# A change to a kernel

A Trainium2 kernel in raw Bass. Each change is traced through the code before it is run; then its result is given, and at the end why.

## The inputs

From the reference program:

~~~python
kernel_name = 'mk_prb_d1_jaxref_r8_7519e2'
~~~

The reference program's inputs, by name, type and shape:

~~~text
L0_attn_x: float32 [4, 1024, 128]
L0_attn_rby: float32 [3]
L0_attn_Wq: float32 [128, 128]
L0_attn_bq: float32 [128]
L0_attn_Wk: float32 [128, 128]
L0_attn_bk: float32 [128]
L0_attn_Wv: float32 [128, 128]
L0_attn_bv: float32 [128]
L0_attn_Wo: float32 [128, 128]
L0_attn_bo: float32 [128]
L0_attn_ln_gamma: float32 [128]
L0_attn_ln_beta: float32 [128]
L0_ffn_gate_w: float32 [128, 8]
L0_ffn_gate_b: float32 [8]
L0_ffn_w1: float32 [8, 128, 512]
L0_ffn_b1: float32 [8, 512]
L0_ffn_w2: float32 [8, 512, 128]
L0_ffn_b2: float32 [8, 128]
~~~

## The kernel

This version passes the check below. Parts that the changes do not touch are left out, as marked.

~~~python
from contextlib import ExitStack
import concourse.bass as bass
from concourse import mybir
F32 = mybir.dt.float32
BF16 = mybir.dt.bfloat16
F32R = mybir.dt.float32r
ALU = mybir.AluOpType
ACT = mybir.ActivationFunctionType
AX_X = mybir.AxisListType.X
P = 128
B, S, D = 4, 1024, 128
H, DK = 16, 8
NT = S // P
E, F = 8, 512
FT = F // P
CH = 512
NC = S // CH
U = 4
NG = H // U
NU = B * NG
NW = NU * NC
PARTS = 3
PROD = PARTS * PARTS * DK
KR = 96
KR2 = KR + PARTS
RING = 4
HALF = 2 * S
ITEMS = 16
LEAD = 3
PI = 3.14159265358979
PI_DOWN = 3.1415925
TILES = E * FT
CHUNKS = B * NC
LAG = 2
PARTS_STORES = PARTS * NG * 16
TAIL_STEPS = 16
ORDER = "0I1P23TI"
TENSION = abs(1.0 - 1.0)
PHASE = 0.1
EPS_ADAPTIVE = 0.1 * 1.2246467991473532e-16
ROUND = 1.5 * 2.0 ** 23
TWO_PI_HI = 6.28125
TWO_PI_LO = 6.283185307179586 - 6.28125
class Chain:
    def __init__(self, eng, sem):
        self.eng, self.sem, self.n, self.base, self.outer = eng, sem, 0, 0, []
    def done(self, ins):
        ins.then_inc(self.sem, 1)
        self.n += 1
    def settle(self):
        self.eng.wait_ge(self.sem, self.base + self.n)
    def link(self, ins):
        self.done(ins)
        self.settle()
    def turn(self, i, per_turn):
        self.outer.append((self.base, self.n, per_turn))
        self.base = self.base + i * per_turn
    def end_turns(self, turns):
        self.base, start, per_turn = self.outer.pop()
        assert self.n - start == per_turn, (self.n - start, per_turn)
        self.n = start + turns * per_turn
def row(vec, n=P):
    return vec.partition_broadcast(n)
def build(nc, x, rby, wqT, bq, wkT, bk, wvT, bv, woT, bo, gamma, beta, gate_w, gate_b, w1, b1T, w2, b2T,
          ident_in, freq, pos, rank_in, out):
    with ExitStack() as whole:
        def sb(ctx, name, shape, dt=F32):
            return ctx.enter_context(nc.sbuf_tensor(name, shape, dt))
        def sem(name):
            return whole.enter_context(nc.semaphore(name))
        qk_parts = nc.dram_tensor("qk_parts", (2, NU, PARTS, DK, U, S), BF16, kind="Internal").ap()
        mask_rows = nc.dram_tensor("mask_rows", (B, E, S), BF16, kind="Internal").ap()
        xp_rows = nc.dram_tensor("xp_rows", (B, S, D), F32, kind="Internal").ap()
        attn_sums = nc.dram_tensor("attn_sums", (2, B, P, S), F32, kind="Internal").ap()
        bank = whole.enter_context(nc.psum_tensor("bank", [P, 8, CH], F32))
        X = sb(whole, "X", [P, B * NT, D])
        V = sb(whole, "V", [P, B * NT, D])
# ... lines 78 to 149 left out
        max_ready = sem("max_ready")
        max_turned = sem("max_turned")
        maxT_ready = sem("maxT_ready")
        maxT_parts = sem("maxT_parts")
# ... lines 154 to 157 left out
        av_done = sem("av_done")
        sums_out = sem("sums_out")
        sums_stored = sem("sums_stored")
# ... lines 161 to 175 left out
        def two_banks(i):
            return bank[:, i:i + 2, :].rearrange("p c s -> p (c s)")
        with ExitStack() as experts:
# ... lines 179 to 184 left out
            XTH = sb(experts, "XTH", [P, B * S], F32R)
            XTL = sb(experts, "XTL", [P, B * S], F32R)
            with ExitStack() as one:
# ... lines 188 to 215 left out
                def tiles(t, b):
                    return t[:, bass.ds(b * NT, NT), :]
                def spread(t):
                    return t.unsqueeze(2).to_broadcast([P, NT, E])
                ranks = order[:].unsqueeze(1).to_broadcast([P, NT, E])
                with nc.Block() as block:
                    @block.sync
                    def _(sp):
                        xv = x.rearrange("b (t p) d -> p (b t) d", p=P)
                        for b in range(B):
                            sp.dma_start(X[:, b * NT:(b + 1) * NT, :], xv[:, b * NT:(b + 1) * NT, :]).then_inc(x_in[b], 16)
                        for dst, src in ((ident[:], ident_in), (gw[:], gate_w), (wq[:], wqT), (wk[:], wkT), (wv[:], wvT)):
                            sp.dma_start(dst, src).then_inc(weights_in, 16)
                        for dst, src in ((B1[:], b1T), (B2[:], b2T), (wo[:], woT)):
                            sp.dma_start(dst, src).then_inc(late_in, 16)
                        def move(b, first=False):
                            if not first:
                                sp.wait_ge(low_ready, 2 * b)
                            pair = bass.ds(b * (E // B), E // B)
                            sp.dma_start(raw[:, 0], w1[pair].rearrange("e d f -> d e f")).then_inc(experts_in, 16)
                            for i in range(E // B):
                                sp.dma_start(raw[:, 1, i, :].rearrange("p (t d) -> p t d", d=D),
                                             w2[bass.ds(b * (E // B) + i, 1)].rearrange(
                                                 "o (t p) d -> p (o t) d", p=P)).then_inc(experts_in, 16)
                            sp.wait_ge(xp_ready, b + 1)
                            sp.dma_start(xp_rows[bass.ds(b, 1)].rearrange("o (t p) d -> p (o t) d", p=P),
                                         xs[:]).then_inc(xp_stored, 16)
                            sp.wait_ge(maskT_ready, b + 1)
                            sp.dma_start(mask_rows[bass.ds(b, 1)].rearrange("o e s -> (o e) s"),
                                         maskT[:]).then_inc(mask_stored, 16)
                            for m, ready, stored in ((0, q_parts, q_stored), (1, k_parts, k_stored)):
                                sp.wait_ge(ready, b + 1)
                                for n in range(PARTS):
                                    for g in range(NG):
                                        rows = slice(g * U * DK, (g + 1) * U * DK)
                                        sp.dma_start(qk_parts[m, bass.ds(b * NG + g, 1), n].rearrange(
                                            "o d u s -> u (o d) s"), parts[rows, m, n, :]).then_inc(stored, 16)
                        move(0, first=True)
                        with sp.Fori(1, B) as b:
                            move(b)
                        sp.wait_ge(late_in, 3 * 16)
                        sp.wait_ge(xp_stored, B * 16)
                        sp.wait_ge(mask_stored, B * 16)
                        sp.wait_ge(q_stored, B * PARTS_STORES)
                        sp.wait_ge(k_stored, B * PARTS_STORES)
                    @block.scalar
                    def _(act):
# ... lines 263 to 273 left out
                        nc.scalar.activation(std, var, ACT.Sqrt).then_inc(std_ready, 1)
                        def front(b, first=False):
                            if not first:
                                act.wait_ge(gate_ready, b)
                                act.wait_ge(xn_split, b)
                            act.wait_ge(xn_turned, b + 1)
                            nc.scalar.copy(xnT[:], two_banks(0)).then_inc(xnT_ready, 1)
                            nc.scalar.copy(XTH[:, bass.ds(b * S, S)], two_banks(0)).then_inc(xnT_ready, 1)
                            act.wait_ge(xp_turned, b + 1)
                            nc.scalar.copy(xpT[:], two_banks(2)).then_inc(xpT_ready, 1)
                            act.wait_ge(prob_in, b + 1)
                            nc.scalar.activation(gate[:, 2], gate[:, 1], ACT.Exp).then_inc(prob_exp, 1)
# ... lines 286 to 301 left out
                            act.wait_ge(q_rest, b + 1)
                            nc.scalar.copy(parts[:, 0, 1, :], q32[:]).then_inc(q_second, 1)
                            act.wait_ge(k_rest, b + 1)
                            nc.scalar.copy(parts[:, 1, 1, :], k32[:]).then_inc(k_second, 1)
                            if not first:
                                act.wait_ge(mask_stored, b * 16)
                            act.wait_ge(mask_turned, b + 1)
                            nc.scalar.copy(maskT[:], bank[0:E, 6:8, :].rearrange("p c s -> p (c s)")).then_inc(maskT_ready, 1)
                            if not first:
                                act.wait_ge(low_ready, 2 * b)
                            act.wait_ge(experts_in, b * (3 * 16) + 3 * 16)
                            pair = bass.ds(b * (E // B), E // B)
                            nc.scalar.copy(W1H[:, pair, :], raw[:, 0]).then_inc(high_ready, 1)
                            nc.scalar.copy(W2H[:, pair, :], raw[:, 1]).then_inc(high_ready, 1)
                        front(0, first=True)
                        with act.Fori(1, B) as b:
                            front(b)
                    @block.vector
                    def _(dve):
# ... lines 321 to 368 left out
                        ch.link(v.reciprocal(rstd, rstd))
                        def normalise(b, first=False):
                            if not first:
                                dve.wait_ge(xn_turned, b)
# ... lines 373 to 379 left out
                        GATE_STEPS = 16
                        def front(b, ahead=True):
                            dve.wait_ge(xnT_ready, 2 * b + 2)
                            v.tensor_tensor(XTL[:, bass.ds(b * S, S)], xnT[:], XTH[:, bass.ds(b * S, S)].bitcast(F32),
# ... lines 384 to 421 left out
                    @block.gpsimd
                    def _(pool):
                        tt = nc.gpsimd.tensor_tensor
                        def encode(b, first=False):
                            pool.wait_ge(xn_ready, b + 1)
                            if not first:
                                pool.wait_ge(xp_turned, b)
                                pool.wait_ge(xp_stored, b * 16)
                            tt(xs[:], xc[:], pe_[:], ALU.add).then_inc(xp_ready, 1)
                        def front(b, ahead=True):
                            pool.wait_ge(k_read, 2 * b + 2)
                            tt(k32[:], k32[:], parts[:, 1, 0, :], ALU.subtract).then_inc(k_rest, 1)
                            if ahead:
                                encode(b + 1)
                            pool.wait_ge(k_second, b + 1)
                            tt(parts[:, 1, 2, :], k32[:], parts[:, 1, 1, :], ALU.subtract).then_inc(k_parts, 1)
                            pool.wait_ge(high_ready, 2 * b + 2)
                            pair = bass.ds(b * (E // B), E // B)
                            tt(W1L[:, pair, :], raw[:, 0], W1H[:, pair, :].bitcast(F32),
                               ALU.subtract).then_inc(low_ready, 1)
                            tt(W2L[:, pair, :], raw[:, 1], W2H[:, pair, :].bitcast(F32),
                               ALU.subtract).then_inc(low_ready, 1)
                        pool.wait_ge(pe_ready, 1)
                        encode(0, first=True)
                        with pool.Fori(0, B - 1) as b:
                            front(b)
                        front(B - 1, ahead=False)
                    @block.tensor
                    def _(pe):
                        mm, turned = nc.tensor.matmul, nc.tensor.transpose
                        pe.wait_ge(weights_in, 5 * 16)
                        def front(b, first=False):
                            if not first:
                                pe.wait_ge(k_read, 2 * b)
                            pe.wait_ge(xn_ready, b + 1)
                            for t in range(NT):
                                last = turned(bank[:, t // 4, (t % 4) * P:(t % 4 + 1) * P], xc[:, t, :], ident[:])
                            last.then_inc(xn_turned, 1)
                            if not first:
                                pe.wait_ge(v_read, b)
                            pe.wait_ge(xp_ready, b + 1)
                            for t in range(NT):
                                last = turned(bank[:, 2 + t // 4, (t % 4) * P:(t % 4 + 1) * P], xs[:, t, :], ident[:])
                            last.then_inc(xp_turned, 1)
                            if not first:
                                pe.wait_ge(maskT_ready, b)
                            pe.wait_ge(xnT_ready, 2 * b + 2)
                            for t in range(NT):
                                last = mm(bank[:, 7, t * E:(t + 1) * E], xnT[:, t * P:(t + 1) * P], gw[:], start=True, stop=True)
                            last.then_inc(gate_ready, 1)
                            pe.wait_ge(xpT_ready, b + 1)
                            for c in range(NC):
                                last = mm(bank[:, 4 + c, :], wq[:], xpT[:, c * CH:(c + 1) * CH], start=True, stop=True)
                            last.then_inc(q_ready, 1)
                            for c in range(NC):
                                last = mm(bank[:, c, :], wk[:], xpT[:, c * CH:(c + 1) * CH], start=True, stop=True)
                            last.then_inc(k_ready, 1)
                            for t in range(NT):
                                last = mm(bank[:, 2 + t // 4, (t % 4) * P:(t % 4 + 1) * P], xpT[:, t * P:(t + 1) * P], wv[:],
                                          start=True, stop=True)
                            last.then_inc(v_ready, 1)
                            pe.wait_ge(mask_ready, b + 1)
                            for t in range(NT):
                                last = turned(bank[0:E, 6 + t // 4, (t % 4) * P:(t % 4 + 1) * P], mask[:, t, :], ident[:])
                            last.then_inc(mask_turned, 1)
                        front(0, first=True)
                        with pe.Fori(1, B) as b:
                            front(b)
            HIDDEN = (0, 1, 6, 7)
            CREDIT_SPLIT, CREDIT_USED, CREDIT_RELU, CREDIT_SUM, CREDIT_BASE = 2, 4, 8, 2, 1
            with ExitStack() as one:
                mask_all = sb(one, "mask_all", [P, 2, E, CH], BF16)
                hid = sb(one, "hid", [P, 2, CH])
                HH = sb(one, "HH", [P, FT, CH], F32R)
                HL = sb(one, "HL", [P, FT, CH], F32R)
                masked = sb(one, "masked", [P, 2, CH])
                acc = sb(one, "acc", [P, CH])
                with nc.Block() as block:
                    @block.sync
                    def _(sp):
                        def load_mask(c):
                            b, half = c >> 1, c & 1
                            if not isinstance(c, int):
                                b = b & (B - 1)
                                sp.compute_val(b)
                                sp.compute_val(half)
                                sp.wait_ge(mask_spread, c * 16)
                                sp.wait_ge(sum_read, (c - 1) * E + CREDIT_SUM)
                            elif c:
                                sp.wait_ge(mask_spread, c * 16)
                            sp.dma_start(mask_all[:, bass.ds(half, 1)].rearrange("p o e s -> p (o e) s"),
                                         mask_rows[bass.ds(b, 1), :, bass.ds(half * CH, CH)].rearrange(
                                             "o e s -> (o e) s").partition_broadcast(P)).then_inc(mask_spread, 16)
                        load_mask(0)
                        load_mask(1)
                        with sp.Fori(2, CHUNKS) as c:
                            load_mask(c)
                        sp.wait_ge(mask_spread, CHUNKS * 16)
                    @block.scalar
                    def _(act):
                        with act.Fori(0, CHUNKS) as c:
                            for j in range(TILES):
                                e, t, n = j // FT, j % FT, c * TILES + j
                                act.wait_ge(hid_ready, n + 1)
                                act.wait_ge(hid_split, n - 1 + CREDIT_SPLIT)
                                act.wait_ge(hid_used, n - 3 + CREDIT_USED)
                                nc.scalar.activation(hid[:, j % 2, :], bank[:, HIDDEN[t], :], ACT.Relu,
                                                     bias=B1[:, e, t:t + 1]).then_inc(hid_relu, 1)
                                nc.scalar.activation(HH[:, t, :], bank[:, HIDDEN[t], :], ACT.Relu,
                                                     bias=B1[:, e, t:t + 1]).then_inc(hid_relu, 1)
                    @block.vector
                    def _(dve):
                        v = nc.vector
                        v.memset(masked[:, 0, 0:1], 0.0).then_inc(hid_split, CREDIT_SPLIT)
                        v.memset(masked[:, 0, 1:2], 0.0).then_inc(hid_used, CREDIT_USED)
                        v.memset(masked[:, 0, 2:3], 0.0).then_inc(hid_relu, CREDIT_RELU)
                        v.memset(masked[:, 0, 3:4], 0.0).then_inc(sum_read, CREDIT_SUM)
                        v.memset(masked[:, 0, 4:5], 0.0).then_inc(base_ready, CREDIT_BASE)
                        def split(c, j):
                            n = c * TILES + j
                            dve.wait_ge(hid_relu, 2 * n + 2 + CREDIT_RELU)
                            v.tensor_tensor(HL[:, j % FT, :], hid[:, j % 2, :], HH[:, j % FT, :].bitcast(F32),
                                            ALU.subtract).then_inc(hid_split, 1)
                        def take(c, e, first=False):
                            n = c * E + e
                            dve.wait_ge(hid_used, n * FT + FT + CREDIT_USED)
                            if e == 0:
                                dve.wait_ge(mask_spread, c * 16 + 16)
                                if not first:
                                    dve.wait_ge(acc_turned, c)
                            dst = acc[:] if e == 0 else masked[:, e % 2, :]
                            v.scalar_tensor_tensor(dst, bank[:, 2 + e % 2, :], B2[:, e:e + 1],
                                                   mask_all[:, bass.ds(c & 1, 1), e, :].rearrange("p o s -> p (o s)"),
                                                   ALU.add, ALU.mult).then_inc(sum_read, 1)
                        def add(c, e):
                            dve.wait_ge(sum_read, c * E + e + 1 + CREDIT_SUM)
                            if e > 1:
                                dve.wait_ge(acc_ready, c * (E - 1) + e - 1)
                            v.tensor_tensor(acc[:], acc[:], masked[:, e % 2, :], ALU.add).then_inc(acc_ready, 1)
                        def give(c):
                            dve.wait_ge(acc_turned, c + 1)
                            xt = X[:, bass.ds(c * (NT // NC), NT // NC), :]
                            v.tensor_tensor(xt, xt, bank[:, 5, :].rearrange("p (t d) -> p t d", d=D),
                                            ALU.add).then_inc(base_ready, 1)
                        def chunk(c, first=False):
                            for j in range(TILES):
                                e = j // FT
                                split(c, j)
                                if j % FT == 2 and e:
                                    take(c, e - 1, first)
                                if j % FT == 3 and e > 1:
                                    add(c, e - 1)
                                if not first and j == 2:
                                    take(c - 1, E - 1)
                                if not first and j == 3:
                                    add(c - 1, E - 1)
                                if not first and j == 7:
                                    give(c - 1)
                        dve.wait_ge(beta_added, B)
                        chunk(0, first=True)
                        with dve.Fori(1, CHUNKS) as c:
                            chunk(c)
                        take(CHUNKS - 1, E - 1)
                        add(CHUNKS - 1, E - 1)
                        give(CHUNKS - 1)
                    @block.gpsimd
                    def _(pool):
                        for b in range(B):
                            xt = X[:, b * NT:(b + 1) * NT, :]
                            nc.gpsimd.tensor_tensor(xt, xt, beta_row[:].unsqueeze(1).to_broadcast([P, NT, D]),
                                                    ALU.add).then_inc(beta_added, 1)
                    @block.tensor
                    def _(pe):
                        mm, turned = nc.tensor.matmul, nc.tensor.transpose
                        def first_weights(c, j):
                            e, t, n = j // FT, j % FT, c * TILES + j
                            pe.wait_ge(hid_relu, 2 * (n - 3) + CREDIT_RELU)
                            dst, cols, at = bank[:, HIDDEN[t], :], slice(t * P, (t + 1) * P), bass.ds(c * CH, CH)
                            mm(dst, W1H[:, e, cols], XTH[:, at], start=True, stop=False)
                            mm(dst, W1H[:, e, cols], XTL[:, at], start=False, stop=False)
                            mm(dst, W1L[:, e, cols], XTH[:, at], start=False, stop=True).then_inc(hid_ready, 1)
                        def second_weights(c, j):
                            e, t = j // FT, j % FT
                            if t == 0:
                                pe.wait_ge(sum_read, c * E + e - 1 + CREDIT_SUM)
                            pe.wait_ge(hid_split, c * TILES + j + 1 + CREDIT_SPLIT)
                            dst, cols = bank[:, 2 + e % 2, :], slice(t * P, (t + 1) * P)
                            mm(dst, W2H[:, e, cols], HH[:, t, :], start=(t == 0), stop=False)
                            mm(dst, W2H[:, e, cols], HL[:, t, :], start=False, stop=False)
                            last = mm(dst, W2L[:, e, cols], HH[:, t, :], start=False, stop=(t == FT - 1))
                            last.then_inc(hid_used, 1)
                        def turn(c):
                            pe.wait_ge(acc_ready, c * (E - 1) + E - 1)
                            pe.wait_ge(base_ready, c + CREDIT_BASE)
                            for t in range(NT // NC):
                                last = turned(bank[:, 5, t * P:(t + 1) * P], acc[:, t * P:(t + 1) * P], ident[:])
                            last.then_inc(acc_turned, 1)
                        def chunk(c, first=False):
                            for j in range(TILES):
                                first_weights(c, j)
                                if j >= LAG:
                                    second_weights(c, j - LAG)
                                elif not first:
                                    second_weights(c - 1, TILES + j - LAG)
                                if j == 5 and not first:
                                    turn(c - 1)
                        chunk(0, first=True)
                        with pe.Fori(1, CHUNKS) as c:
                            chunk(c)
                        second_weights(CHUNKS - 1, TILES - 2)
                        second_weights(CHUNKS - 1, TILES - 1)
                        turn(CHUNKS - 1)
        STEPS = NT
        WIDE = (4, 5, 0, 1)
        CREDIT_AV, CREDIT_EXP, CREDIT_ITEM, CREDIT_PAIR = STEPS, 2, 2, 1
        CREDIT_MAX, CREDIT_SUMS = PARTS * 16, 2 * U * 16
        UC = U * S
        LOADS = 2 * PARTS
        CREDIT_UNIT = LOADS * 16
        with ExitStack() as two:
            QS = sb(two, "QS", [KR2, RING * UC], BF16)
            KS = sb(two, "KS", [KR2, RING * UC], BF16)
            probs = sb(two, "probs", [P, 2, U, CH])
            VS = sb(two, "VS", [P, STEPS, U, 32])
            row_max = sb(two, "row_max", [P, ITEMS])
            neg_max = sb(two, "neg_max", [P, ITEMS])
            maxT = sb(two, "maxT", [ITEMS, P])
            zeros = sb(two, "zeros", [ITEMS, P])
            max_rest = sb(two, "max_rest", [ITEMS, P])
            max_parts = sb(two, "max_parts", [ITEMS, PARTS, P], BF16)
            sums = sb(two, "sums", [P, 2, CH])
            blank = sb(two, "blank", [KR - PROD, S], BF16)
            one_row = sb(two, "one_row", [PARTS, S], BF16)
            with nc.Block() as block:
                @block.sync
                def _(sp):
                    def ahead(*values):
                        for value in values:
                            if not isinstance(value, int):
                                sp.compute_val(value)
                    def load_unit(u):
                        slot = u & (RING - 1)
                        ahead(slot)
                        cols = bass.ds(slot * UC, UC)
                        sp.wait_ge(unit_in, u * (LOADS * 16) + CREDIT_UNIT)
                        for i in range(PARTS):
                            rows = slice(i * PARTS * DK, (i + 1) * PARTS * DK)
                            sp.dma_start(KS[rows, cols], qk_parts[1, bass.ds(u, 1)].rearrange(
                                "o n d u s -> (o n d) (u s)")).then_inc(unit_in, 16)
                            q = qk_parts[0, bass.ds(u, 1), i].rearrange("o d u s -> (o d) (u s)")
                            sp.dma_start(QS[rows, cols], q.unsqueeze(0).to_broadcast([PARTS, DK, UC])).then_inc(unit_in, 16)
                    def load_max(v):
                        slot = v & (2 * RING - 1)
                        ahead(slot)
                        sp.wait_ge(maxT_parts, v + 2)
                        sp.wait_ge(max_in, v * (PARTS * 16) + CREDIT_MAX)
                        for n in range(PARTS):
                            sp.dma_start(QS[KR + n:KR + n + 1, bass.ds(slot * HALF, HALF)],
                                         max_parts[:, n, :]).then_inc(max_in, 16)
                    def store_sums(w):
                        b, g, c = (w >> 3) & (B - 1), (w >> 1) & (NG - 1), w & (NC - 1)
                        ahead(b, g, c)
                        sp.wait_ge(sums_out, w + 1 + CREDIT_PAIR)
                        sp.wait_ge(sums_stored, w * (U * 16) + CREDIT_SUMS)
                        for u in range(U):
                            dst = attn_sums[:, bass.ds(b, 1), bass.ds(g * (U * DK) + u * DK, DK), bass.ds(c * CH, CH)]
                            sp.dma_start(dst.rearrange("m o d q -> (m o) d q"),
                                         sums[32 * u:32 * u + 2 * DK, bass.ds(c, 1), :]).then_inc(sums_stored, 16)
                    with sp.Fori(0, RING) as u:
                        load_unit(u)
                    with sp.Fori(0, LEAD) as v:
                        load_max(v)
                    load_max(LEAD)
                    with sp.Fori(0, NU - RING) as u:
                        store_sums(2 * u)
                        load_max(2 * u + (LEAD + 1))
                        store_sums(2 * u + 1)
                        ahead((u + RING) & (RING - 1))
                        sp.wait_ge(av_done, u * (NC * STEPS) + (NC * STEPS + CREDIT_AV))
                        load_unit(u + RING)
                        load_max(2 * u + (LEAD + 2))
                    with sp.Fori(2 * (NU - RING), NW - LEAD - 1) as w:
                        store_sums(w)
                        load_max(w + (LEAD + 1))
                    with sp.Fori(NW - LEAD - 1, NW) as w:
                        store_sums(w)
                    sp.wait_ge(sums_stored, NW * (U * 16) + CREDIT_SUMS)
                @block.tensor
                def _(pe):
                    mm = nc.tensor.matmul
                    def max_item(i, v):
                        if i == 0:
                            pe.wait_ge(unit_in, (v >> 1) * (LOADS * 16) + (LOADS * 16 + CREDIT_UNIT))
                        pe.wait_ge(item_read, v * ITEMS + (i - 1 + CREDIT_ITEM))
                        head, tile = i // NT, i % NT
                        at = (v & 7) * HALF + head * S
                        for c in range(NC):
                            last = mm(bank[:, 2 * (i % 2) + c, :], QS[0:KR, bass.ds(at + tile * P, P)],
                                      KS[0:KR, bass.ds(at + c * CH, CH)], start=True, stop=True)
                        last.then_inc(item_ready, 1)
                    def turn_max(v):
                        pe.wait_ge(max_ready, v + 1)
                        nc.tensor.transpose(bank[0:ITEMS, 7, 0:P], neg_max[:], ident[:]).then_inc(max_turned, 1)
                    def logits(w, t, u, wide=False, after_narrow=False):
                        if t == 0 and u == 0:
                            pe.wait_ge(max_in, (w >> 1) * (2 * PARTS * 16) + (2 * PARTS * 16 + CREDIT_MAX))
                        back = U if wide and not (after_narrow and t == 0) else 2
                        pe.wait_ge(exp_out, w * (STEPS * U) + (t * U + u + 1 - back + CREDIT_EXP))
                        at = ((w >> 1) & (RING - 1)) * UC + u * S
                        mm(bank[:, WIDE[u] if wide else 4 + u % 2, :], KS[:, bass.ds(at + t * P, P)],
                           QS[:, bass.ds(at + (w & 1) * CH, CH)], start=True, stop=True).then_inc(logits_ready, 1)
                    def product(w, t):
                        if t == 0:
                            pe.wait_ge(sums_out, w + CREDIT_PAIR)
                        pe.wait_ge(v_staged, (w >> 1) * STEPS + (t + 1))
                        pe.wait_ge(exp_out, w * (STEPS * U) + (t * U + U + CREDIT_EXP))
                        for u in range(U):
                            last = mm(bank[32 * u:32 * u + 32, 6, :], VS[:, t, u, :], probs[:, t % 2, u, :],
                                      start=(t == 0), stop=(t == STEPS - 1))
                        last.then_inc(av_done, 1)
                    def pair(w, items=True, turn=True, before=True):
                        wide = dict(wide=not items, after_narrow=turn)
                        if not items and turn:
                            pe.wait_ge(item_read, NW * ITEMS + CREDIT_ITEM)
                        for t in range(STEPS):
                            k = 0
                            for what in (ORDER if items else "01P2T3"):
                                if what in "0123":
                                    logits(w, t, int(what), **wide)
                                elif what == "I":
                                    max_item(2 * t + k, w + LEAD)
                                    k += 1
                                elif what == "P" and t:
                                    product(w, t - 1)
                                elif what == "P" and before:
                                    product(w - 1, STEPS - 1)
                                elif what == "T" and turn and t == 1:
                                    turn_max(w + (LEAD - 1))
                            if "T" not in ORDER and turn and t == 2:
                                turn_max(w + (LEAD - 1))
                    pe.wait_ge(pads_first, 2 * 16)
                    for i in range(ITEMS):
                        max_item(i, 0)
                    pe.wait_ge(pads_rest, 3 * 16)
                    with pe.Fori(1, LEAD) as v:
                        for i in range(ITEMS):
                            max_item(i, v)
                            if i == 3:
                                turn_max(v - 1)
                    pair(0, before=False)
                    with pe.Fori(1, NW - LEAD) as w:
                        pair(w)
                    pair(NW - LEAD, items=False)
                    with pe.Fori(NW - LEAD + 1, NW) as w:
                        pair(w, items=False, turn=False)
                    product(NW - 1, STEPS - 1)
                @block.scalar
                def _(act):
                    def pad(dst, src, signal):
                        rows, times = src.shape[0], dst.shape[1] // S
                        act.dma_start(dst.rearrange("p (n s) -> p n s", s=S),
                                      src[:].unsqueeze(1).to_broadcast([rows, times, S])).then_inc(signal, 16)
                    act.wait_ge(blank_ready, 2)
                    for operand in (KS, QS):
                        pad(operand[PROD:KR, 0:UC], blank, pads_first)
                    for operand in (KS, QS):
                        pad(operand[PROD:KR, UC:RING * UC], blank, pads_rest)
                    pad(KS[KR:KR2, :], one_row, pads_rest)
                    def exponentials(w, wide):
                        for t in range(STEPS):
                            act.wait_ge(av_done, w * STEPS + (t - 1 + CREDIT_AV))
                            for u in range(U):
                                act.wait_ge(logits_ready, w * (STEPS * U) + (t * U + u + 1))
                                nc.scalar.activation(probs[:, t % 2, u, :], bank[:, WIDE[u] if wide else 4 + u % 2, :],
                                                     ACT.Exp).then_inc(exp_out, 1)
                    with act.Fori(0, NW - LEAD) as w:
                        exponentials(w, wide=False)
                    with act.Fori(NW - LEAD, NW) as w:
                        exponentials(w, wide=True)
                @block.vector
                def _(dve):
                    v_ = nc.vector
                    v_.memset(blank[:], 0.0).then_inc(blank_ready, 1)
                    v_.memset(one_row[:], 1.0).then_inc(blank_ready, 1)
                    v_.memset(row_max[:, 0:1], 0.0).then_inc(item_read, CREDIT_ITEM)
                    v_.memset(row_max[:, 1:2], 0.0).then_inc(exp_out, CREDIT_EXP)
                    v_.memset(row_max[:, 2:3], 0.0).then_inc(av_done, CREDIT_AV)
                    v_.memset(row_max[:, 3:4], 0.0).then_inc(sums_stored, CREDIT_SUMS)
                    v_.memset(row_max[:, 4:5], 0.0).then_inc(max_in, CREDIT_MAX)
                    v_.memset(row_max[:, 7:8], 0.0).then_inc(unit_in, CREDIT_UNIT)
                    v_.memset(row_max[:, 5:6], 0.0).then_inc(sums_out, CREDIT_PAIR)
                    v_.memset(row_max[:, 6:7], 0.0).then_inc(maxT_parts, 1)
                    def reduce_item(i, v):
                        dve.wait_ge(item_ready, v * ITEMS + (i + 1))
                        v_.tensor_reduce(row_max[:, i:i + 1], two_banks(2 * (i % 2)), AX_X,
                                         ALU.max).then_inc(item_read, 1)
                    def negate(v):
                        dve.wait_ge(item_read, v * ITEMS + (ITEMS + CREDIT_ITEM))
                        v_.tensor_scalar(neg_max[:], row_max[:], -1.0, None, ALU.mult).then_inc(max_ready, 1)
                        dve.wait_ge(max_ready, v + 1)
                    def take_turned(v):
                        dve.wait_ge(max_turned, v + 1)
                        dve.wait_ge(maxT_parts, v + 1)
                        v_.tensor_copy(maxT[:], bank[0:ITEMS, 7, 0:P]).then_inc(maxT_ready, 1)
                    def take_sums(w):
                        dve.wait_ge(av_done, w * STEPS + (STEPS + CREDIT_AV))
                        dve.wait_ge(sums_stored, w * (U * 16) + CREDIT_SUMS - U * 16)
                        v_.tensor_copy(sums[:, bass.ds(w & 1, 1), :].rearrange("p o q -> p (o q)"),
                                       bank[:, 6, :]).then_inc(sums_out, 1)
                    def pair(w, items=True, turn=True, before=True):
                        if before:
                            take_sums(w - 1)
                        for t in range(STEPS):
                            if items:
                                reduce_item(2 * t, w + LEAD)
                            if turn and t == 2:
                                take_turned(w + (LEAD - 1))
                            if items:
                                reduce_item(2 * t + 1, w + LEAD)
                        if items:
                            negate(w + LEAD)
                    for i in range(ITEMS):
                        reduce_item(i, 0)
                    negate(0)
                    with dve.Fori(1, LEAD) as v:
                        for i in range(ITEMS):
                            reduce_item(i, v)
                            if i == 4:
                                take_turned(v - 1)
                        negate(v)
                    pair(0, before=False)
                    with dve.Fori(1, NW - LEAD) as w:
                        pair(w)
                    pair(NW - LEAD, items=False)
                    with dve.Fori(NW - LEAD, NW) as w:
                        take_sums(w)
                @block.gpsimd
                def _(pool):
                    ch = Chain(pool, pool_chain)
                    def stage_v(u, t):
                        pool.wait_ge(av_done, u * (NC * STEPS) + (t + 1))
                        pool.wait_ge(ones_set, 1)
                        at = bass.ds(((u >> 2) & (B - 1)) * NT + t, 1)
                        nc.gpsimd.tensor_copy(VS[:, t, :, 0:DK],
                                              V[:, at, bass.ds((u & (NG - 1)) * (U * DK), U * DK)].rearrange(
                                                  "p o (u d) -> p (o u) d", d=DK)).then_inc(v_staged, 1)
                    def split_max(v):
                        pool.wait_ge(maxT_ready, v + 1)
                        pool.wait_ge(max_in, v * (PARTS * 16) + CREDIT_MAX)
                        pool.wait_ge(ones_set, 1)
                        ch.link(nc.gpsimd.tensor_tensor(max_parts[:, 0, :], maxT[:], zeros[:], ALU.add))
                        ch.link(nc.gpsimd.tensor_tensor(max_rest[:], maxT[:], max_parts[:, 0, :], ALU.subtract))
                        ch.link(nc.gpsimd.tensor_tensor(max_parts[:, 1, :], max_rest[:], zeros[:], ALU.add))
                        nc.gpsimd.tensor_tensor(max_parts[:, 2, :], max_rest[:], max_parts[:, 1, :],
                                                ALU.subtract).then_inc(maxT_parts, 1)
                    nc.gpsimd.memset(zeros[:], 0.0)
                    nc.gpsimd.memset(VS[:], 1.0).then_inc(ones_set, 1)
                    for t in range(STEPS):
                        stage_v(0, t)
                    split_max(0)
                    split_max(1)
                    with pool.Fori(0, NU - 1) as u:
                        ch.turn(u, 2 * 3)
                        split_max(2 * u + 2)
                        stage_v(u + 1, 0)
                        stage_v(u + 1, 1)
                        split_max(2 * u + 3)
                        for t in range(2, STEPS):
                            stage_v(u + 1, t)
                        ch.end_turns(NU - 1)
        with ExitStack() as three:
            numer = sb(three, "numer", [P, B, S])
            denom = sb(three, "denom", [P, B, S])
            XP = sb(three, "XP", [P, B * NT, D])
            outT = sb(three, "outT", [P, 2, S])
            y = sb(three, "y", [P, 2, NT, D])
            result = sb(three, "result", [P, 2, NT, D])
            bn2 = sb(three, "bn2", [P, NT, 6])
            mean_var2 = sb(three, "mean_var2", [P, NT, 2])
            v8, s8, r8, shift = (sb(three, n, [P, 2, NT]) for n in ("v8", "s8", "r8", "shift"))
            with nc.Block() as block:
                @block.sync
                def _(sp):
                    ov = out.rearrange("b (t p) d -> b p t d", p=P)
                    for b in range(B):
                        for m, dst in ((1, denom), (0, numer)):
                            sp.dma_start(dst[:, b, :], attn_sums[m, b]).then_inc(tail_in[b], 16)
                        sp.dma_start(XP[:, b * NT:(b + 1) * NT, :],
                                     xp_rows[b].rearrange("(t p) d -> p t d", p=P)).then_inc(tail_xp[b], 16)
                    for b in range(B):
                        sp.wait_ge(result_ready, b + 1)
                        sp.dma_start(ov[b], result[:, b % 2]).then_inc(result_out, 16)
                        sp.wait_ge(result_out, b * 16 + 16)
                @block.scalar
                def _(act):
                    for b in range(B):
                        act.wait_ge(row_var, b + 1)
                        nc.scalar.activation(s8[:, b % 2], v8[:, b % 2], ACT.Sqrt).then_inc(row_std, 1)
                        act.wait_ge(row_scale, b + 1)
                        for t in range(NT):
                            last = nc.scalar.activation(y[:, b % 2, t, :], y[:, b % 2, t, :], ACT.Identity,
                                                        bias=shift[:, b % 2, t:t + 1], scale=r8[:, b % 2, t:t + 1])
                        last.then_inc(row_norm, NT)
                @block.tensor
                def _(pe):
                    for b in range(B):
                        pe.wait_ge(outT_ready, b + 1)
                        if b >= 2:
                            pe.wait_ge(y_ready, b - 1)
                        for t in range(NT):
                            last = nc.tensor.matmul(bank[:, 2 * (b % 2) + t // 4, (t % 4) * P:(t % 4 + 1) * P],
                                                    outT[:, b % 2, t * P:(t + 1) * P], wo[:], start=True, stop=True)
                        last.then_inc(proj_ready, 1)
                @block.vector
                def _(dve):
                    v = nc.vector
                    ch = Chain(dve, tail_chain)
                    def divide(b):
                        dve.wait_ge(tail_in[b], 32)
                        if b >= 2:
                            dve.wait_ge(proj_ready, b - 1)
                        ch.link(v.reciprocal(denom[:, b, :], denom[:, b, :]))
                        v.scalar_tensor_tensor(outT[:, b % 2, :], numer[:, b, :], OUT_FACTOR, denom[:, b, :],
                                               ALU.mult, ALU.mult).then_inc(outT_ready, 1)
                    def statistics(b):
                        dve.wait_ge(proj_ready, b + 1)
                        dve.wait_ge(xpb_ready, b + 1)
                        if b >= 2:
                            dve.wait_ge(result_ready, b - 1)
                        h = b % 2
                        v.tensor_tensor(y[:, h], two_banks(2 * h).rearrange("p (t d) -> p t d", d=D),
                                        XP[:, b * NT:(b + 1) * NT, :], ALU.add).then_inc(y_ready, 1)
                        dve.wait_ge(y_ready, b + 1)
                        for t in range(NT):
                            ch.done(v.bn_stats(bn2[:, t, :], y[:, h, t, :]))
                        ch.settle()
                        for t in range(NT):
                            ch.done(v.bn_aggr(mean_var2[:, t, :], bn2[:, t, :]))
                        ch.settle()
                        v.tensor_scalar(v8[:, h], mean_var2[:, :, 1], LN_EPS, None, ALU.add).then_inc(row_var, 1)
                    def scale_rows(b):
                        h = b % 2
                        dve.wait_ge(row_std, b + 1)
                        ch.link(v.reciprocal(r8[:, h], s8[:, h]))
                        ch.link(v.tensor_tensor(r8[:, h], r8[:, h], v8[:, h], ALU.mult))
                        ch.link(v.tensor_tensor(r8[:, h], r8[:, h], s8[:, h], ALU.add))
                        ch.link(v.tensor_scalar(r8[:, h], r8[:, h], 0.5, None, ALU.mult))
                        ch.link(v.reciprocal(r8[:, h], r8[:, h]))
                        v.scalar_tensor_tensor(shift[:, h], mean_var2[:, :, 0], -1.0, r8[:, h], ALU.mult,
                                               ALU.mult).then_inc(row_scale, 1)
                        dve.wait_ge(row_scale, b + 1)
                    def gammas(b):
                        h = b % 2
                        dve.wait_ge(row_norm, (b + 1) * NT)
                        v.tensor_tensor(y[:, h], y[:, h], gam_row[:].unsqueeze(1).to_broadcast([P, NT, D]),
                                        ALU.mult).then_inc(gam_done, 1)
                    divide(0)
                    for b in range(B):
                        statistics(b)
                        if b + 1 < B:
                            divide(b + 1)
                        scale_rows(b)
                        if b:
                            gammas(b - 1)
                    gammas(B - 1)
                @block.gpsimd
                def _(pool):
                    tt = nc.gpsimd.tensor_tensor
                    def residual(b):
                        pool.wait_ge(tail_xp[b], 16)
                        xp = XP[:, b * NT:(b + 1) * NT, :]
                        tt(xp, xp, bo_row[:].unsqueeze(1).to_broadcast([P, NT, D]), ALU.add).then_inc(xpb_ready, 1)
                    residual(0)
                    residual(1)
                    for b in range(B):
                        if b + 2 < B:
                            residual(b + 2)
                        if b >= 2:
                            pool.wait_ge(result_out, (b - 1) * 16)
                        pool.wait_ge(gam_done, b + 1)
                        tt(result[:, b % 2], y[:, b % 2], X[:, b * NT:(b + 1) * NT, :], ALU.add).then_inc(result_ready, 1)
def kernel(**inputs):
# ... lines 1004 to 1006 left out
    def take(name):
        return np.asarray(inputs[name])
    nc = bacc.Bacc("TRN2", target_bir_lowering=False, num_devices=1)
    laid = {
        "x": take("L0_attn_x"), "rby": take("L0_attn_rby"),
# ... lines 1012 to 1025 left out
    for name, a in laid.items():
        arrays[f"in_{name}"] = np.ascontiguousarray(a)
        args.append(nc.dram_tensor(f"in_{name}", arrays[f"in_{name}"].shape, mybir.dt.from_np(a.dtype),
                                   kind="ExternalInput").ap())
    out = nc.dram_tensor("out_0", (B, S, D), F32, kind="ExternalOutput").ap()
# ... lines 1031 to 1033 left out
~~~

## The check

Each version is built for the chip and then run in the instruction-level simulator with its race detector on. The run must end, and the outputs must be finite and agree with the reference within bounds. A version can fail by a data race, a semaphore race, a deadlock, NaN or inf, wrong values, a read of memory that it has not written, or a refusal by the build. The simulator fills memory that was never written with NaN and refuses most reads of bytes that still belong to an earlier tile.

## Change 1, to the kernel above

~~~diff
--- before.py
+++ after.py
@@ -787,17 +787,35 @@
                     for operand in (KS, QS):
                         pad(operand[PROD:KR, UC:RING * UC], blank, pads_rest)
                     pad(KS[KR:KR2, :], one_row, pads_rest)
-                    def exponentials(w, wide):
+                    def take_turned(v):
+                        act.wait_ge(max_turned, v + 1)
+                        act.wait_ge(maxT_parts, v + 1)
+                        nc.scalar.copy(maxT[:], bank[0:ITEMS, 7, 0:P]).then_inc(maxT_ready, 1)
+                    def take_sums(w):
+                        act.wait_ge(av_done, w * STEPS + (STEPS + CREDIT_AV))
+                        act.wait_ge(sums_stored, w * (U * 16) + CREDIT_SUMS - U * 16)
+                        nc.scalar.copy(sums[:, bass.ds(w & 1, 1), :].rearrange("p o q -> p (o q)"),
+                                       bank[:, 6, :]).then_inc(sums_out, 1)
+                    def exponentials(w, wide=False, turn=True, before=True):
                         for t in range(STEPS):
                             act.wait_ge(av_done, w * STEPS + (t - 1 + CREDIT_AV))
                             for u in range(U):
                                 act.wait_ge(logits_ready, w * (STEPS * U) + (t * U + u + 1))
                                 nc.scalar.activation(probs[:, t % 2, u, :], bank[:, WIDE[u] if wide else 4 + u % 2, :],
                                                      ACT.Exp).then_inc(exp_out, 1)
-                    with act.Fori(0, NW - LEAD) as w:
-                        exponentials(w, wide=False)
-                    with act.Fori(NW - LEAD, NW) as w:
-                        exponentials(w, wide=True)
+                                if before and t == 0 and u == 1:
+                                    take_sums(w - 1)
+                                if turn and t == 2 and u == 1:
+                                    take_turned(w + (LEAD - 1))
+                    for v in range(LEAD - 1):
+                        take_turned(v)
+                    exponentials(0, before=False)
+                    with act.Fori(1, NW - LEAD) as w:
+                        exponentials(w)
+                    exponentials(NW - LEAD, wide=True)
+                    with act.Fori(NW - LEAD + 1, NW) as w:
+                        exponentials(w, wide=True, turn=False)
+                    take_sums(NW - 1)
                 @block.vector
                 def _(dve):
                     v_ = nc.vector
@@ -819,42 +837,10 @@
                         dve.wait_ge(item_read, v * ITEMS + (ITEMS + CREDIT_ITEM))
                         v_.tensor_scalar(neg_max[:], row_max[:], -1.0, None, ALU.mult).then_inc(max_ready, 1)
                         dve.wait_ge(max_ready, v + 1)
-                    def take_turned(v):
-                        dve.wait_ge(max_turned, v + 1)
-                        dve.wait_ge(maxT_parts, v + 1)
-                        v_.tensor_copy(maxT[:], bank[0:ITEMS, 7, 0:P]).then_inc(maxT_ready, 1)
-                    def take_sums(w):
-                        dve.wait_ge(av_done, w * STEPS + (STEPS + CREDIT_AV))
-                        dve.wait_ge(sums_stored, w * (U * 16) + CREDIT_SUMS - U * 16)
-                        v_.tensor_copy(sums[:, bass.ds(w & 1, 1), :].rearrange("p o q -> p (o q)"),
-                                       bank[:, 6, :]).then_inc(sums_out, 1)
-                    def pair(w, items=True, turn=True, before=True):
-                        if before:
-                            take_sums(w - 1)
-                        for t in range(STEPS):
-                            if items:
-                                reduce_item(2 * t, w + LEAD)
-                            if turn and t == 2:
-                                take_turned(w + (LEAD - 1))
-                            if items:
-                                reduce_item(2 * t + 1, w + LEAD)
-                        if items:
-                            negate(w + LEAD)
-                    for i in range(ITEMS):
-                        reduce_item(i, 0)
-                    negate(0)
-                    with dve.Fori(1, LEAD) as v:
+                    with dve.Fori(0, NW) as v:
                         for i in range(ITEMS):
                             reduce_item(i, v)
-                            if i == 4:
-                                take_turned(v - 1)
                         negate(v)
-                    pair(0, before=False)
-                    with dve.Fori(1, NW - LEAD) as w:
-                        pair(w)
-                    pair(NW - LEAD, items=False)
-                    with dve.Fori(NW - LEAD, NW) as w:
-                        take_sums(w)
                 @block.gpsimd
                 def _(pool):
                     ch = Chain(pool, pool_chain)
~~~

### Trace

1. The diff by hunk.
 - Scalar block: `take_turned(v)` and `take_sums(w)` are added. They read bank 7 rows 0:16 and bank 6, write `maxT` and `sums`, and increment `maxT_ready` and `sums_out`.
 - Scalar block: `exponentials` gains `turn` and `before`, with the two calls placed after u == 1 of t == 0 and t == 2. The loops are re-cut as 0, 1..NW-LEAD-1, NW-LEAD, then the rest, with two `take_turned` calls in front and one `take_sums` behind.
 - Vector block: both helpers and `pair` go. `reduce_item` and `negate` now run in one `Fori(0, NW)`.

2. Constants. NG = 4, NU = 16, NC = 2, NW = 32, STEPS = 8, U = 4, LEAD = 3, ITEMS = 16, CREDIT_AV = 8, CREDIT_EXP = 2, CREDIT_ITEM = 2, CREDIT_PAIR = 1, CREDIT_MAX = 48, CREDIT_SUMS = 128. The old vector code ran items v = 0..2 and then w + 3 for w = 0..28, so v = 0..31. The new loop covers the same 32.

3. Count of `take_turned`. Old: v = 0, 1 in the prologue; w + 2 for w = 0..29, since `pair(NW - LEAD, items=False)` keeps turn. That is v = 0..31. New: `range(2)` gives 0, 1; w = 0 gives 2; w = 1..28 gives 3..30; w = 29 gives 31; w = 30, 31 give none. Total 32. `take_sums`: w - 1 for w = 1..31, then 31. Total 32. Both counts agree.

4. Does the vector queue lose a needed wait? `negate(v)` overwrites `neg_max`, which `turn_max(v-1)` reads on TensorE. Formerly `take_turned(v-1)` waited `max_turned >= v` on the vector queue before `negate(v)`. That wait is removed. What remains is `item_read >= v*16 + 18` (including credit), fulfilled by vector's own reductions, which wait `item_ready >= v*16 + 16`, incremented by the matmul of `max_item(15, v)`. In TensorE program order, `turn_max(v-1)` is issued after item 3 in the prologue, or at t == 1 of `pair`, for w + 2 = v - 1 with items v = w + 3. It precedes item 15 of v. The Trainium skill's TensorE page states that MATMULs start and complete in program order, and that a transpose is a MATMUL in transpose mode. Hence item 15's increment follows the transpose's completion, and vector waits on it. Ordered through `item_ready`.

5. Same question for the last one. `turn_max(31)` runs at t == 1 of `pair(29, items=False)`, and no later `negate` exists. It waits `max_ready >= 32`, met by `negate(31)`. Nothing follows it on `neg_max`.

6. Does `row_max` remain guarded? `reduce_item(0, v+1)` overwrites column 0 after `negate(v)` read it. `negate` ends with `dve.wait_ge(max_ready, v + 1)`, which is kept. Closed.

7. Bank 7 overwrite: `turn_max(v)` writes bank 7 rows 0:16 while ScalarE may still read v - 1. Formerly vector read it and vector's later `item_read` increments gated TensorE. In the old pair, `take_turned(w+2)` preceded `reduce_item(5, w+3)` on vector, and `turn_max(w+3)` in the next pair followed items that waited on later `item_read`. Now the read is on ScalarE. In pair w, ScalarE does `take_turned(w+2)` after the exp (t = 2, u = 1) and before the exp (t = 2, u = 2). TensorE's next transpose is in pair w + 1, t = 1, ORDER "0I1P23TI": "T" comes after logits 0..3 of t = 1. Those wait `exp_out >= (w+1)*32 + (4 + 4 - 2 + 2)` = (w+1)*32 + 8, with credit 2, so 32(w+1) + 6 exponentials done. Those come later than the copy in ScalarE's queue; the skill calls that queue strict FIFO. The race detector's view of in-order same-engine completion is the same reliance that the `item_read` form had on vector, with later reductions covering an earlier copy. Ordered.

8. Prologue of bank 7. TensorE: items of v = 0; then v = 1 with `turn_max(0)` after item 3; v = 2 with `turn_max(1)` after item 3; then `pair(0)` whose `turn_max(2)` comes at t = 1. ScalarE: `take_turned(0)`, `take_turned(1)`, then `exponentials(0)`. What orders `turn_max(1)`, the second write of bank 7, after ScalarE's read for v = 0? The waits of TensorE between the two transposes are as follows.
 - `max_item(i, 1)` for i = 4..15 and `max_item(i, 2)` for i = 0..3: `item_read`, now incremented by vector only, and `unit_in` at i = 0.
 - `turn_max(1)`: `max_ready >= 2`, from `negate(1)`.

9. Do any of these depend on ScalarE's copy? `reduce_item` waits only `item_ready`; `negate` waits only `item_read` and its own `max_ready`. Formerly `take_turned(0)` stood after `reduce_item(4, 1)` on vector, so `negate(1)` came behind it. Now vector has no link to ScalarE's copy. `unit_in` for v = 2, `max_item(0, 2)`: (2 >> 1)*96 + 192 = 288, credit 96 and two loads. `load_unit(0..3)` on sync wait `unit_in >= u*96 + 96`; none depends on `maxT_ready`. So no edge reaches ScalarE's read of v = 0 before the transpose of v = 1 writes the same bank, rows 0:16.

10. Could the read be implied by some other chain? `maxT_ready` leads to `split_max` on GpSimd, to `maxT_parts`, to `load_max` on sync, to `max_in`, awaited by TensorE first at `logits(0, 0, 0)`, after both transposes. `load_max(0)` comes after all four `load_unit` calls on sync, so `unit_in` does not lie downstream of it. `pads_rest` is awaited before v = 1, and its DMAs are issued by ScalarE before `take_turned(0)`, so they also lie upstream. No path exists.

11. The transpose for v = 1 and the read for v = 0 are therefore unordered. In time they are about 16 items apart, so values would probably come out right; also `take_turned(1)` may be held on `maxT_parts >= 2` while GpSimd finishes `split_max(0)`, but the next transpose, in `pair(0)`, is behind `logits(0, ...)`.

12. Check of that later one: `turn_max(2)` comes after `logits(0,1,3)`, which needs `exp_out` from `exponentials(0)`, behind `take_turned(1)`. Ordered. Only the v = 0 read against the v = 1 write stands open.

13. A semaphore consequence: `max_turned >= 1` can be met only by the first transpose, since increments are ordered on TensorE. No separate fault there.

14. Bank 6. `product(w, 0)` waits `sums_out >= w + 1`, now from ScalarE, meaning w copies. `take_sums(w-1)` after exp (t = 0, u = 1) waits `av_done >= (w-1)*8 + 16`, the end of `product(w-1, 7)`. In TensorE order "0I1P", that product follows logits 0 and 1 of w only, which need older exponentials. ScalarE needs logits 0 and 1 to arrive there. No cycle. In the wide tail "01P2T3" the same holds. At w = 31 the final `product(31, 7)` precedes the last `take_sums`.

15. Stall of `take_turned(w+2)` at t = 2, u = 1: it needs `turn_max(w+2)` at t = 1, issued before logits 0 of t = 2. It also needs `maxT_parts >= w + 3`, hence `split_max(w+1)` by GpSimd, which waits `max_in` from `load_max(w)` and, every second one, two `stage_v` calls. Those need `av_done` up to u*16 + 2 with credit 8, earlier products. No cycle. For `pair(29)`, the wait `item_read >= 514` is vector's 512 plus 2, met freely.

16. Operands. ScalarE reads fp32 PSUM and writes fp32 SBUF, which the skill's PSUM page permits; banks 6 and 7 are not touched by vector here.

17. Weighing. Counts, deadlock and operands close. The open point is bank 7 in the prologue: the ScalarE read of transpose 0 and TensorE's write of transpose 1 share bytes, and no wait links them, because the link ran through vector's program order and was removed. A race detector going by ordering should report this on any schedule, before any wrong value. The forecast is a data race on bank 7.

Verdict before the run: it fails with a data race (chance of passing: 12 in 100).

### Result

The version failed with a data race.

~~~text
PsumBankConflict: PSUM bank conflict (core 0): PE WRITE(bank) and the earlier Activation READ(bank) both use PSUM bank 7, partitions 0-31, and nothing orders them: the earlier instruction is Activation instruction #585 and engine PE is only synchronized with Activation instructions through #579.
Prior Instruction I-4743 : ACT TensorCopy wait:S[maxT_parts]>=1 out=[dt.float32@maxT_set:[[128, 16], [1, 128]]] in=[dt.float32@bank_set+3584:[[4096, 16], [1, 128]]]  update:S[maxT_ready]++1
Current Instruction I-3229 :  PE Matmult wait:S[max_ready]>=R[PE_PE___fori_3160_i_snap_3163] out=[dt.float32@bank_set+3584:[[4096, 16], [1, 128]]] in=[dt.float32@ident_set:[[128, 128], [1, 128]], dt.float32@neg_max_set:[[16, 128], [1, 16]]] start_tensor_calc=True stop_tensor_calc=True is_transpose=True tile_size=(128, 32) tile_position=(0, 0)  update:S[max_turned]++1
~~~

## Trying a fix

Steps 8 to 11 found this: `I-4743`, waiting `maxT_parts` >= 1, is `take_turned(0)` reading bank 7, Activation #585; PE, synchronized through #579, writes it in `I-3229`, `turn_max(1)`. PE needs `maxT_ready` counted between both prologue transposes; later ones have `exp_out`.

~~~diff
--- before.py
+++ after.py
@@ -769,4 +769,6 @@
                             if i == 3:
                                 turn_max(v - 1)
+                            if i == ITEMS - 2:
+                                pe.wait_ge(maxT_ready, v)
                     pair(0, before=False)
                     with pe.Fori(1, NW - LEAD) as w:
~~~

Turn v of the prologue now ends only after v copies, so copy 0 precedes `turn_max(1)` and copy 1 precedes `turn_max(2)`; the counts are 1 and 2. The new risk is a deadlock: copy 1 needs `maxT_parts` >= 2, met by the credit and `split_max(0)`, which needs only copy 0 and credits. Later pairs rest on `exp_out`. A second hidden race on moved reads is possible but unlikely. Chance of passing: 88 in 100.

The patched version passed the check.

The pass confirms that `pe.wait_ge(maxT_ready, v)` cures the race and that the new wait does not deadlock in the simulator; the patched version was not run on a chip. At v = 2 the wait adds order already given by `exp_out`, and holds item 15 behind copy 1. "needs only copy 0 and credits" is false: `split_max(0)` also waits `ones_set`, from GpSimd's own memset.

## Why change 1 failed

The Trainium skill's PSUM page gives the rule: accesses by two engines to one bank × quadrant need a semaphore, since the hardware does not arbitrate. Before the change, `take_turned(0)` preceded `negate(1)` on the vector queue, so TensorE's `max_ready` wait covered it.

By that page an overlap on the chip would raise `PSUM_COLLISION` and mostly give the reader wrong data. The 16 items between the transposes do not order the read before the write.

The trace in hindsight. The forecast was right. Steps 8 to 10 decided it.

Step 7's order and count do not hold for the hand-over to `pair(29)`. That pair uses "01P2T3" with `back` equal to U at t == 1, so its transpose follows logits 0 to 2 and `product(29, 0)`, which waits for 32*29 + 4 exponentials. These still come after the copy of v = 30, so "Ordered" stands.

Step 15 is false in "two `stage_v` calls" and "up to u*16 + 2": `split_max(2u+2)` also stands behind `stage_v(u, 2)` to `stage_v(u, 7)`, whose waits reach u*16 + 8. Less the credit of 8 that is u*16 products, all of earlier units, so its finding of no cycle stands.

To carry over. When a PSUM read moves to another engine, list what its place in the old queue implied for other engines' accesses to that bank × quadrant, and check the prologue trips separately, where waits that cover the steady loop may not yet exist.
